# A change to a kernel

A Trainium2 kernel in Tile for eight cores. Each change is traced through the code before it is run; then its result is given, and at the end why.

## The inputs

From the reference program:

~~~python
kernel_name = 'mk_vit_tower_cls_d1_tok_img768_r4_4b7ce9'
~~~

The reference program's inputs, by name, type and shape, before any split over the cores:

~~~text
x: bfloat16 [64, 3, 224, 224]
cls_tok: bfloat16 [1, 1, 192]
L0_tok_W_lin: bfloat16 [192, 768]
L0_tok_b_lin: bfloat16 [192]
L0_tok_cls_token: bfloat16 [1, 192]
L0_attn_w_qkv: bfloat16 [576, 192]
L0_attn_w_proj: bfloat16 [192, 192]
L0_attn_b_proj: bfloat16 [192]
L0_ffn_w_in: bfloat16 [1024, 192]
L0_ffn_g_in: bfloat16 [192]
L0_ffn_w_out: bfloat16 [192, 512]
L0_ffn_g_out: bfloat16 [512]
~~~

## The kernel

This version passes the check below.

~~~python
import numpy as np
import ml_dtypes
import concourse.bass as bass
import concourse.tile as tile
from concourse import mybir
from concourse.libnrt import (
    PhysicalAddress,
    get_dma_mask_from_physical,
    logical_to_physical_core_id,
)
F32 = mybir.dt.float32
BF16 = mybir.dt.bfloat16
F16 = mybir.dt.float16
ACT = mybir.ActivationFunctionType
ALU = mybir.AluOpType
AX = mybir.AxisListType
NCORE = 8
NIMG = 8
T = 198
NTOK = NIMG * T
NT = 13
D = 192
HEADS = 12
M16 = 1536.0
LEAD = {"qkv": -0.42, "patch": 3.03, "emb": 0.63, "ffn": 2.23, "tern": 1.43}
NHS = 3
PAIR_US = 0.45
UPPEN = 0.8
PV_US = 0.13
PE_RATE = 1550.0
WEIGHT = {"DVE": 0.6, "ACT": 0.2, "Pool": 0.0}
def input_shard_spec():
    return {}
def _tables():
    ident = np.eye(128, dtype=np.float32)
    inv = 1.0 / 10000.0 ** (np.arange(0, 16, 2, dtype=np.float32) / 16.0)
    fr = np.arange(T, dtype=np.float32)[:, None] * inv[None, :]
    fr = np.repeat(fr, 2, axis=-1)
    blk = np.concatenate([np.cos(fr).T, np.sin(fr).T], 0)
    cs = np.tile(blk, (4, 1)).astype(np.float32)
    dup = np.zeros((128, 128), np.float32)
    for h in range(4):
        for a in range(32):
            for b in range(32):
                if a % 16 == b % 16:
                    dup[h * 32 + a, h * 32 + b] = 1.0
    sel = np.zeros((3, NTOK), np.float32)
    for i in range(NIMG):
        sel[0, i * T] = 1.0
        sel[1, i * T + 1] = 1.0
        sel[2, i * T + 2:(i + 1) * T] = 1.0
    r = np.arange(128)
    bmask = ((r[:, None] // 32 == r[None, :] // 32) & (r[None, :] % 32 < 16)).astype(np.float32)
    bf = np.concatenate([ident, dup, bmask], 1).astype(ml_dtypes.bfloat16)
    return bf, sel.astype(ml_dtypes.bfloat16), ident.astype(np.float16), cs
class Flow:
    LAT = 0.18
    def __init__(self, slots):
        self.free = dict(slots)
        self.threads = []
        self.busy = {}
        self.now = 0.0
        self.n = 0
        self.util = {}
    def spawn(self, gen, prio, at=None):
        th = {"gen": gen, "prio": prio, "ready": self.now if at is None else at, "req": None, "done": False, "rel": (), "seq": self.n}
        self.n += 1
        self.threads.append(th)
        return th
    def _advance(self, th):
        try:
            th["req"] = th["gen"].send(th.pop("choice", None))
        except StopIteration:
            th["done"] = True
            self.threads.remove(th)
    def run(self):
        while self.threads:
            moved = True
            while moved:
                moved = False
                for th in list(self.threads):
                    if th["ready"] <= self.now:
                        if th["rel"]:
                            for k in th["rel"]:
                                self.free[k] += 1
                            th["rel"] = ()
                            moved = True
                        if th["req"] is None:
                            self._advance(th)
                            moved = True
                        elif callable(th["req"]) and th["req"]():
                            th["req"] = None
                            moved = True
                order = sorted((t for t in self.threads if t["ready"] <= self.now and t["req"] is not None and not callable(t["req"])),
                               key=lambda t: (t["prio"], t["seq"]))
                for th in order:
                    eng, us, acq, rel = th["req"]
                    if any(self.free[k] < acq.count(k) for k in acq):
                        continue
                    ways = [(eng, us)] if isinstance(eng, str) else eng
                    eng, us = min(ways, key=lambda w: max(self.busy.get(w[0], 0.0), self.now) + w[1] + (WEIGHT.get(w[0], 0.0) if len(ways) > 1 else 0.0))
                    if self.busy.get(eng, 0.0) > self.now:
                        continue
                    th["choice"] = eng
                    for k in acq:
                        self.free[k] -= 1
                    self.busy[eng] = self.now + us
                    self.util.setdefault(eng, []).append((self.now, self.now + us))
                    th["ready"] = self.now + us + self.LAT
                    th["rel"] = rel
                    th["req"] = None
                    self._advance(th)
                    if th["done"]:
                        tail = {"gen": (_ for _ in ()), "prio": 0, "ready": th["ready"], "req": None, "done": False, "rel": rel, "seq": self.n}
                        self.threads.append(tail)
                    moved = True
                    break
            later = [t["ready"] for t in self.threads if t["ready"] > self.now]
            later += [b for b in self.busy.values() if b > self.now]
            if not later:
                assert not self.threads, [(t["prio"], t["req"]) for t in self.threads][:8]
                break
            self.now = min(later)
def S_(eng, *rest):
    if not isinstance(eng, str):
        rest = (0.0,) + rest
    us, acq, rel = (rest + ((), ()))[:3]
    return (eng, us, tuple(acq), tuple(rel))
def pe(n, cols):
    return n * max(cols, 40) / PE_RATE + 0.01
def act(cols):
    return 0.06 + cols * 0.000833
def dve(cols):
    return 0.07 + cols * 0.00104
def mover(n, bf=False):
    return [("ACT", act(n)), ("DVE", dve(n // 2 if bf else n))]
def mover2(n, bf=False):
    return [("DVE", dve(n // 2 if bf else n)), ("ACT", act(n))]
def rows(t):
    return min(128, NTOK - t * 128)
def kernel(tc, ins, outs):
    nc = tc.nc
    ins = {k: v[tuple(slice(None) for _ in v.shape)] for k, v in ins.items()}
    x = ins["x"]
    out = outs[0][:, :, :].flatten_outer_dims()
    tb, tsel, t16, tcs = _tables()
    tb_d = nc.inline_tensor(tb, name="tab_bf")
    sel_d = nc.inline_tensor(tsel, name="tab_sel")
    t16_d = nc.inline_tensor(t16, name="tab_f16")
    cs_d = nc.inline_tensor(tcs, name="tab_cs")
    recv = nc.dram_tensor("recv_rows", [(NCORE - 1) * NTOK, D], BF16)
    PIECES = [(0, 3), (3, 6), (6, 9), (9, 11), (11, 12), (12, 13)]
    with tc.tile_pool(name="const", bufs=1) as cp, \
            tc.tile_pool(name="patch", bufs=1) as xp, \
            tc.tile_pool(name="work", bufs=2) as wp, \
            tc.tile_pool(name="ffn", bufs=4) as fp, \
            tc.tile_pool(name="small", bufs=6) as sp, \
            tc.tile_pool(name="psum", bufs=1, space=bass.MemoryType.PSUM) as pp:
        TAGS = {"s": (1, 6144), "m": (5, 2048)}
        def bank(dt, name, tag):
            n, size = TAGS[tag]
            return pp.tile([128, size // mybir.dt.size(dt)], dt, tag=tag, bufs=n, name=name)
        def half(dt):
            return bank(dt, "ps_m", "m"), "m"
        def copy(eng, dst, src, add=None):
            if eng == "ACT":
                if add is None:
                    nc.scalar.copy(dst, src)
                else:
                    nc.scalar.activation(dst, src, ACT.Copy, bias=add)
            elif add is None:
                nc.vector.tensor_copy(dst, src)
            else:
                nc.vector.tensor_scalar(out=dst, in0=src, scalar1=add, scalar2=None, op0=ALU.add)
        PG = [(0, 3), (3, 6), (6, 8)]
        xg = [xp.tile([(b - a) * 42, 16 * 224], BF16, name=f"xg{g}") for g, (a, b) in enumerate(PG)]
        def load_x(g, eng):
            ia, ib = PG[g]
            eng.dma_start(out=xg[g][:], in_=x[bass.ds(first + ia, ib - ia)].rearrange("n c (py pi) w -> (n c py) (pi w)", pi=16))
        tabs = cp.tile([128, 384], BF16, name="tabs")
        wl = xp.tile([96, 2, 768], BF16, name="wl")
        wq = xp.tile([96, 6, D], BF16, name="wq")
        wpj = xp.tile([96, 2, D], BF16, name="wpj")
        wi = xp.tile([128, 8, D], BF16, name="wi")
        wo = xp.tile([96, 2, 512], BF16, name="wo")
        cs = cp.tile([128, T], F32, name="cs")
        id16 = cp.tile([128, 128], F16, name="id16")
        selw = cp.tile([128, D], BF16, name="selw")
        sel = cp.tile([128, NTOK], BF16, name="sel")
        wpT = cp.tile([97, 2, D], BF16, name="wpT")
        gin_b = cp.tile([128, D], BF16, name="gin_b")
        gout_b = cp.tile([128, 512], BF16, name="gout_b")
        nc.vector.memset(selw[:], 0.0)
        nc.vector.memset(sel[:], 0.0)
        def load_x0(ih):
            nc.sync.dma_start(
                out=xg[0][:, ih * 1792:(ih + 1) * 1792],
                in_=x[bass.ds(first, 3)].rearrange("n c (py pi) w -> (n c py) (pi w)", pi=16)[:, ih * 1792:(ih + 1) * 1792],
            )
        first = nc.sync.partition_id() * NIMG
        load_x0(0)
        load_x0(1)
        nc.scalar.dma_start(out=tabs[:], in_=tb_d[:, :])
        nc.scalar.dma_start(out=wl[:], in_=ins["L0_tok_W_lin"].rearrange("(a p) f -> p a f", p=96))
        nc.scalar.dma_start(out=selw[0:1, :], in_=ins["cls_tok"].flatten_outer_dims())
        nc.scalar.dma_start(out=selw[1:2, :], in_=ins["L0_tok_cls_token"])
        nc.scalar.dma_start(out=selw[2:3, :], in_=ins["L0_tok_b_lin"].unsqueeze(0))
        nc.scalar.dma_start(out=sel[0:3, :], in_=sel_d[:, :])
        nc.sync.dma_start(out=wq[:], in_=ins["L0_attn_w_qkv"].rearrange("(a p) f -> p a f", p=96))
        nc.sync.dma_start(out=cs[:], in_=cs_d[:, :])
        load_x(1, nc.sync)
        nc.sync.dma_start(out=wi[:], in_=ins["L0_ffn_w_in"].rearrange("(a p) f -> p a f", p=128))
        nc.sync.dma_start(out=wo[:], in_=ins["L0_ffn_w_out"].rearrange("(a p) f -> p a f", p=96))
        nc.sync.dma_start(out=id16[:], in_=t16_d[:, :])
        load_x(2, nc.sync)
        nc.sync.dma_start(out=wpj[:], in_=ins["L0_attn_w_proj"].rearrange("(a p) f -> p a f", p=96))
        nc.sync.dma_start(out=wpT[96:97, 1, :], in_=ins["L0_attn_b_proj"].unsqueeze(0))
        nc.sync.dma_start(out=gin_b[:], in_=ins["L0_ffn_g_in"].unsqueeze(0).broadcast_to((128, D)))
        nc.sync.dma_start(out=gout_b[:], in_=ins["L0_ffn_g_out"].unsqueeze(0).broadcast_to((128, 512)))
        ident = tabs[:, 0:128]
        dupm = tabs[:, 128:256]
        bmask = tabs[:, 256:384]
        ex = cp.tile([128, 4], F32, name="ex")
        nc.vector.memset(ex[:, 0:1], 0.5)
        nc.vector.memset(ex[:, 1:2], -0.5)
        nc.vector.memset(ex[:, 2:3], -4.0)
        ones_f = cp.tile([128, 128], F32, name="ones_f")
        nc.vector.memset(ones_f[:], 1.0)
        obuf = cp.tile([128, NT, D], BF16, name="obuf")
        d_all = cp.tile([128, NIMG, 24, 1], F32, name="d_all")
        shift = cp.tile([128, 1], F32, name="shift")
        flag = cp.tile([1, NCORE, 8], F32, name="flag")
        mine = cp.tile([1, 8], F32, name="mine")
        nc.vector.memset(flag[:], 0.0)
        xT = cp.tile([128, 6, NTOK], BF16, name="xT")
        for i in range(NIMG):
            nc.vector.memset(xT[:, :, i * T:i * T + 2], 0.0)
        zT = cp.tile([96, 2, NTOK], BF16, name="zT")
        h_all = cp.tile([128, NT, D], F32, name="h_all")
        attnT = cp.tile([97, 2, NTOK], BF16, name="attnT")
        va = [cp.tile([99, 2, HEADS, 17], BF16, name=f"va{s}") for s in range(3)]
        wlT = cp.tile([128, 6, D], BF16, name="wlT")
        wqk = cp.tile([96, 2, 768], BF16, name="wqk")
        wv = cp.tile([96, 2, D], BF16, name="wv")
        winT = cp.tile([96, 2, 1024], BF16, name="winT")
        woutT = cp.tile([128, 4, D], BF16, name="woutT")
        wsc = {}
        SLOTS = {"s": 1, "m": 5, "PT": 2, "qkv": 3, "xr": 3, "ffn": 4, "emb": 4}
        flow = Flow(SLOTS)
        done = set()
        def spawn(gen, prio, at=None):
            return flow.spawn(gen, prio, at)
        def join(*ths):
            return lambda: all(t["done"] for t in ths)
        def prep_wlin():
            for hf in range(2):
                yield S_("PE", pe(6, 96), ["s"])
                ps = bank(BF16, "ps_wl", "s")
                for j in range(3):
                    for a in range(2):
                        o = (j * 2 + a) * 96
                        nc.tensor.transpose(ps[:, o:o + 96], wl[:, a, (hf * 3 + j) * 128:(hf * 3 + j + 1) * 128], ident[:96, :96])
                e = yield S_(mover(576, True), [], ["s"])
                copy(e, wlT[:, hf * 3:hf * 3 + 3, :], ps[:, 0:576].rearrange("p (j f) -> p j f", j=3))
            done.add("wl")
        def prep_wqkv():
            for kc in range(2):
                yield S_("PE", pe(6, 96), ["s"])
                ps = bank(BF16, "ps_wq", "s")
                for a in range(6):
                    nc.tensor.transpose(ps[:96, a * 96:(a + 1) * 96], wq[:, a, kc * 96:(kc + 1) * 96], ident[:96, :96])
                src = ps[:96, 0:384].rearrange("p (h d) -> p h d", d=16)
                srcp = ps[:96, 0:384].rearrange("p (h i two) -> p h i two", i=8, two=2)
                dst = wqk[:, kc, :].rearrange("p (h e) -> p h e", e=32)
                dstp = wqk[:, kc, :].rearrange("p (h e i two) -> p h e i two", e=2, i=8, two=2)
                yield S_("ACT", act(384) + act(192))
                nc.scalar.copy(dst[:, :, 0:16], src)
                nc.scalar.activation(dstp[:, :, 1, :, 0], srcp[:, :, :, 1], ACT.Copy, scale=-1.0)
                yield S_("ACT", 2 * act(192), [], ["s"])
                nc.scalar.copy(dstp[:, :, 1, :, 1], srcp[:, :, :, 0])
                nc.scalar.copy(wv[:, kc, :], ps[:96, 384:576])
            done.add("wqkv")
        def prep_bound():
            yield lambda: "wqkv" in done
            rsum = cp.tile([128, 6], F32, name="rsum")
            for part in range(2):
                yield S_("PE", pe(6, 128), ["m"])
                ps = bank(F32, "ps_gram", "m")
                for j in range(3):
                    w = wqk[:, :, (part * 3 + j) * 128:(part * 3 + j + 1) * 128]
                    for kc in range(2):
                        nc.tensor.matmul(ps[:, j * 128:(j + 1) * 128], lhsT=w[:, kc, :], rhs=w[:, kc, :], start=(kc == 0), stop=(kc == 1))
                yield S_("DVE", 1.0, [], ["m"])
                gm = xp.tile([128, 3, 128], F32, name="gm")
                nc.vector.tensor_tensor(out=gm[:], in0=ps[:, 0:384].rearrange("p (j c) -> p j c", j=3), in1=bmask.unsqueeze(1).broadcast_to((128, 3, 128)), op=ALU.mult)
                nc.vector.tensor_reduce(out=rsum[:, part * 3:part * 3 + 3], in_=gm[:], axis=AX.X, op=ALU.add, apply_absolute_value=True)
            yield S_("DVE", 0.4)
            rmx = cp.tile([128, 2], F32, name="rmx")
            nc.vector.tensor_reduce(out=rmx[:, 0:1], in_=rsum[:], axis=AX.X, op=ALU.max)
            diag = xp.tile([128, 128], F32, name="diag")
            nc.vector.tensor_scalar(out=diag[:], in0=ident, scalar1=rmx[:, 0:1], scalar2=None, op0=ALU.mult)
            yield S_("PE", 0.5, ["m"])
            ps, mk = half(F32)
            nc.tensor.matmul(ps[:, 0:128], lhsT=ones_f[:], rhs=diag[:], start=True, stop=True)
            yield S_("DVE", 0.4, [], [mk])
            nc.vector.tensor_reduce(out=rmx[:, 1:2], in_=ps[:, 0:128], axis=AX.X, op=ALU.max)
            nc.vector.tensor_scalar(out=shift[:], in0=rmx[:, 1:2], scalar1=-48.0 * 1.03, scalar2=75.0, op0=ALU.mult, op1=ALU.add)
            nc.vector.tensor_scalar(out=shift[:], in0=shift[:], scalar1=0.0, scalar2=None, op0=ALU.min)
            yield S_("none", 0.0)
            done.add("bound")
        def prep_wproj():
            yield S_("PE", pe(4, 96), ["m"])
            ps, mk = half(BF16)
            for kc in range(2):
                for a in range(2):
                    o = kc * D + a * 96
                    nc.tensor.transpose(ps[:96, o:o + 96], wpj[:, a, kc * 96:(kc + 1) * 96], ident[:96, :96])
            e = yield S_(mover(384, True), [], [mk])
            copy(e, wpT[:96, :, :], ps[:96, 0:2 * D].rearrange("p (k f) -> p k f", k=2))
            done.add("wp")
        def prep_tern(name, w, P, nfree, total):
            n = nfree[0] * nfree[1]
            red = cp.tile([P, 1], F32, name="red" + name)
            junk = xp.tile([P] + nfree, BF16, name="junk" + name)
            yield S_("ACT", act(n) + 0.15)
            nc.scalar.activation(junk[:], w[:], ACT.Abs, accum_out=red[:])
            yield S_("PE", 0.3, ["m"])
            sm, mk = half(F32)
            nc.tensor.matmul(sm[:, 0:1], lhsT=ones_f[:P, :], rhs=red[:], start=True, stop=True)
            sd = cp.tile([128, 1], F32, name="sd" + name)
            sc = cp.tile([128, 1], F32, name="sc" + name)
            ws = cp.tile([128, 1], F32, name="ws" + name)
            yield S_("DVE", 0.3, [], [mk])
            nc.vector.tensor_scalar(out=sd[:], in0=sm[:, 0:1], scalar1=1.0 / total, scalar2=1e-5, op0=ALU.mult, op1=ALU.max)
            nc.vector.reciprocal(sc[:], sd[:])
            nc.vector.tensor_scalar(out=ws[:], in0=sd[:], scalar1=0.5e-5 if name == "i" else 1e-5, scalar2=None, op0=ALU.mult)
            wsc[name] = ws
            q16 = xp.tile([P] + nfree, F16, name="q16" + name)
            yield S_("Pool", 0.2 + n / 960.0)
            nc.gpsimd.tensor_scalar(out=q16[:], in0=w[:], scalar1=sc[:P], scalar2=M16, op0=ALU.mult, op1=ALU.add)
            yield S_("DVE", 0.1 + n / 3800.0)
            nc.vector.tensor_scalar(out=q16[:], in0=q16[:], scalar1=M16 - 1.0, scalar2=M16 + 1.0, op0=ALU.max, op1=ALU.min)
            if name == "i":
                for kc in range(2):
                    for hf in range(2):
                        yield S_("PE", pe(4, 128), ["m"])
                        ps, mk = half(F16)
                        for a in range(4):
                            nc.tensor.transpose(ps[:96, a * 128:(a + 1) * 128], q16[:, hf * 4 + a, kc * 96:(kc + 1) * 96], id16[:])
                        e = yield S_(mover2(512, True), [], [mk])
                        copy(e, winT[:, kc, hf * 512:(hf + 1) * 512], ps[:96, 0:512], -M16)
            else:
                for hf in range(2):
                    yield S_("PE", pe(4, 96), ["m"])
                    ps, mk = half(F16)
                    for j in range(2):
                        for a in range(2):
                            o = j * D + a * 96
                            jj = hf * 2 + j
                            nc.tensor.transpose(ps[:, o:o + 96], q16[:, a, jj * 128:(jj + 1) * 128], id16[:96, :96])
                    e = yield S_(mover2(384, True), [], [mk])
                    copy(e, woutT[:, hf * 2:hf * 2 + 2, :], ps[:, 0:384].rearrange("p (j f) -> p j f", j=2), -M16)
            done.add("w" + name)
        def patch_part(g, ih, ni=None):
            ia = PG[g][0]
            ni = ni or PG[g][1] - ia
            P = ni * 42
            eng = yield S_([("DVE", 0.55)] + ([("Pool", 1.65)] if g else []), ["xr"])
            xr = xp.tile([P, 14, 128], BF16, name="xr", tag="xr", bufs=3)
            (nc.gpsimd if eng == "Pool" else nc.vector).tensor_copy(
                xr[:].rearrange("p px (pi pj) -> p pi px pj", pj=16),
                xg[g][:P, ih * 1792:(ih + 1) * 1792].rearrange("p (pi px pj) -> p pi px pj", pi=8, px=14),
            )
            for ph in range(2):
                yield S_("PE", pe(7, P), ["m"], ["xr"] if ph else [])
                ps = bank(BF16, "ps_x", "m")
                for k in range(7):
                    nc.tensor.transpose(ps[:, k * P:(k + 1) * P], xr[:, ph * 7 + k, :], ident[:P, :P])
                pv = ps[:, 0:7 * P].rearrange("p (k n c y) -> p k n c y", k=7, n=ni, c=3)
                def evac(n, eng):
                    t0 = (ia + n) * T + 2
                    dst = xT[:, :, t0:t0 + 196].rearrange("p (c i) (y q) -> p c i q y", i=2, y=14)
                    d = dst[:, :, ih, ph * 7:ph * 7 + 7, :]
                    s = pv[:, :, n, :, :].rearrange("p k c y -> p c k y")
                    if eng == "ACT":
                        nc.scalar.copy(d, s)
                    else:
                        nc.vector.tensor_copy(d, s)
                def evac_th(n):
                    e = yield S_([("ACT", 0.3), ("DVE", 0.37)])
                    evac(n, e)
                ths = [spawn(evac_th(n), PRIO["patch", g], flow.now + pe(7, P) + 0.2) for n in range(ni)]
                yield join(*ths)
                yield S_("none", 0.0, [], ["m"])
            done.add(("patch", g, ih))
        def embed_tile(t):
            r = rows(t)
            t0 = t * 128
            need = [("patch", g, ih) for g in range(3) for ih in range(2) if PG[g][0] * T < t0 + r and PG[g][1] * T > t0]
            yield lambda: "wl" in done and all(k in done for k in need)
            yield S_("PE", pe(7, 192), ["m", "emb"])
            ps, mk = half(F32)
            nc.tensor.matmul(ps[:r, :D], lhsT=sel[:, t0:t0 + r], rhs=selw[:], start=True, stop=False)
            for j in range(6):
                nc.tensor.matmul(ps[:r, :D], lhsT=xT[:, j, t0:t0 + r], rhs=wlT[:, j, :], start=False, stop=(j == 5))
            h = h_all[:r, t, :]
            e = yield S_(mover(192), [], [mk])
            copy(e, h, ps[:r, :D])
            yield S_("DVE", 0.27)
            st = sp.tile([128, 6], F32, name="st1")
            nc.vector.bn_stats(st[:r], h)
            yield S_("DVE", 0.075)
            mv = sp.tile([128, 2], F32, name="mv1")
            nc.vector.bn_aggr(mv[:r], st[:r])
            yield S_("Pool", 0.15)
            u = sp.tile([128, 1], F32, name="u1")
            nc.gpsimd.tensor_scalar(out=u[:r], in0=mv[:r, 1:2], scalar1=1.0, scalar2=1e-5, op0=ALU.mult, op1=ALU.add)
            yield S_("Pool", 0.5)
            rs = sp.tile([128, 1], F32, name="rs1")
            nc.gpsimd.tensor_tensor(out=rs[:r], in0=u[:r], in1=ex[:r, 1:2], op=ALU.pow)
            e = yield S_([("DVE", 0.29), ("Pool", 1.1)])
            z = fp.tile([128, D], BF16, name="z", bufs=4)
            (nc.gpsimd if e == "Pool" else nc.vector).tensor_scalar(out=z[:r], in0=h, scalar1=mv[:r, 0:1], scalar2=rs[:r], op0=ALU.subtract, op1=ALU.mult)
            yield S_("PE", pe(2, 128), ["m"])
            pt, mk = half(BF16)
            for kc in range(2):
                nc.tensor.transpose(pt[:96, kc * 128:kc * 128 + r], z[:r, kc * 96:(kc + 1) * 96], ident[:r, :r])
            e = yield S_(mover2(256, True), [], [mk, "emb"])
            copy(e, zT[:, :, t0:t0 + r], pt[:96, 0:256].rearrange("p (k q) -> p k q", k=2)[:, :, :r])
            done.add(("z", t))
        qe, ke = {}, {}
        def qkv_part(g, j):
            c0 = g * T
            qk, kd = qkvt[g]
            yield S_("PE", pe(4, T), ["m"])
            ps, mk = half(F32)
            for a in range(2):
                for kc in range(2):
                    nc.tensor.matmul(ps[:, a * T:(a + 1) * T], lhsT=wqk[:, kc, (a * 3 + j) * 128:(a * 3 + j + 1) * 128], rhs=zT[:, kc, c0:c0 + T], start=(kc == 0), stop=(kc == 1))
            yield S_("DVE", 0.48, [], [mk])
            nc.vector.tensor_tensor(out=qk[:, j], in0=ps[:, 0:2 * T].rearrange("p (a t) -> p a t", a=2), in1=cs[:].unsqueeze(1).broadcast_to((128, 2, T)), op=ALU.mult)
            yield S_("PE", pe(1, T), ["m"])
            ps, mk = half(F32)
            nc.tensor.matmul(ps[:, :T], lhsT=dupm, rhs=qk[:, j, 1], start=True, stop=True)
            e = yield S_(mover(T), [], [mk])
            copy(e, kd[:, j, :], ps[:, :T])
            yield S_("none", 0.0)
            done.add(("qk", g, j))
        qkvt = {}
        def qkv_group(g):
            need = [("z", t) for t in range(NT) if t * 128 < (g + 1) * T]
            yield lambda: "wqkv" in done and all(k in done for k in need)
            yield S_("none", 0.0, ["qkv"])
            qk = wp.tile([128, 3, 2, T], BF16, name="qk", bufs=3)
            kd = wp.tile([128, 3, T], BF16, name="kd", bufs=3)
            qkvt[g] = (qk, kd)
            qe[g], ke[g] = qk[:, :, 0, :], kd
            ths = [spawn(qkv_part(g, j), PRIO["qkv", g]) for j in range(3)]
            yield join(*ths)
        def attn_image(i):
            g = i
            need = [("z", t) for t in range(NT) if t * 128 < (i + 1) * T]
            yield lambda: ("qk", g, 0) in done
            yield S_("none", 0.0, ["PT"])
            PT = wp.tile([99, HEADS, 2, T], BF16, name="PT")
            v_ = va[i % 3]
            expd = set()
            def scores(h0):
                yield lambda: "bound" in done and all(("qk", g, c) in done for c in (h0 // 4, (h0 + 2) // 4))
                yield S_("PE", PAIR_US, ["s"], ["qkv"] if h0 + 3 == HEADS else [])
                s_ps = bank(F32, "ps_s", "s")
                for hf in range(2):
                    for k in range(3):
                        h = h0 + k
                        b = 32 * (h % 4)
                        nc.tensor.matmul(
                            s_ps[:99, k * 512 + hf * T:k * 512 + (hf + 1) * T],
                            lhsT=ke[g][b:b + 32, h // 4, hf * 99:hf * 99 + 99],
                            rhs=qe[g][b:b + 32, h // 4, :],
                            start=True, stop=True,
                        )
                yield S_("ACT", 0.15 + act(1188), [], ["s"])
                nc.scalar.activation(
                    PT[:, h0:h0 + 3].rearrange("p h a q -> p h (a q)"),
                    s_ps[:99, :].rearrange("p (k c) -> p k c", k=3)[:, :, 0:2 * T],
                    ACT.Exp, scale=0.25, bias=shift[:99, :],
                )
                yield S_("none", 0.0)
                expd.update(range(h0, h0 + 3))
            for h in range(0, HEADS, NHS):
                spawn(scores(h), PRIO["attn", i])
            yield S_("PE", pe(4, 192), ["m"])
            ps, mk = half(F32)
            for hf in range(2):
                c0 = i * T + hf * 99
                for kc in range(2):
                    nc.tensor.matmul(ps[:99, hf * D:(hf + 1) * D], lhsT=zT[:, kc, c0:c0 + 99], rhs=wv[:, kc, :], start=(kc == 0), stop=(kc == 1))
            e = yield S_(mover(384), [], [mk])
            copy(e, v_[:, :, :, 0:16], ps[:99, 0:2 * D].rearrange("p (a h d) -> p a h d", a=2, d=16))
            pv = None
            for h0 in range(0, HEADS, NHS):
                yield lambda: all(h in expd for h in range(h0, h0 + NHS))
                yield S_("PE", PV_US * NHS + 0.05, ["m"] if pv is None else [])
                if pv is None:
                    pv, mkv = half(F32)
                for h in range(h0, h0 + NHS):
                    for qt in range(2):
                        o = qt * 204 + h * 17
                        for hf in range(2):
                            nc.tensor.matmul(pv[:, o:o + 17], lhsT=PT[:, h, hf, qt * 70:qt * 70 + 128], rhs=v_[:, hf, h, :], start=(hf == 0), stop=(hf == 1))
            yield S_("DVE", 0.09)
            pvv = pv[:, 0:408].rearrange("p (h e) -> p h e", e=17)
            at = wp.tile([128, 2, D], BF16, name="at")
            R = wp.tile([128, 24, 1], F32, name="R")
            den = d_all[:, i]
            nc.vector.tensor_scalar(out=den, in0=pvv[:, :, 16:17], scalar1=1e-30, scalar2=None, op0=ALU.max)
            yield S_("DVE", 0.27)
            nc.vector.reciprocal(R[:], den)
            yield S_("DVE", 0.47, [], [mkv, "PT"])
            nc.vector.tensor_tensor(out=at[:].rearrange("p a (h d) -> p (a h) d", d=16), in0=pvv[:, :, 0:16], in1=R[:].broadcast_to((128, 24, 16)), op=ALU.mult)
            yield S_("PE", pe(4, 128), ["m"])
            pt, mk = half(BF16)
            for kc in range(2):
                for qt in range(2):
                    o = (kc * 2 + qt) * 128
                    nc.tensor.transpose(pt[:96, o:o + 128], at[:, qt, kc * 96:(kc + 1) * 96], ident[:])
            ptv = pt[:96, 0:512].rearrange("p (k a q) -> p k a q", k=2, a=2)
            e = yield S_(mover2(198, True))
            copy(e, attnT[:96, :, i * T:i * T + 99], ptv[:, :, 0, 0:99])
            e = yield S_(mover2(198, True), [], [mk])
            copy(e, attnT[:96, :, i * T + 99:(i + 1) * T], ptv[:, :, 1, 29:128])
            yield S_("none", 0.0)
            done.add(("attn", i))
        def attn_max(i):
            q_t, kd = qe[i], ke[i]
            v_ = va[0]
            for hf in range(2):
                yield S_("PE", 0.1, ["m"])
                ps, mk = half(F32)
                c0 = i * T + hf * 99
                for kc in range(2):
                    nc.tensor.matmul(ps[:99, :D], lhsT=zT[:, kc, c0:c0 + 99], rhs=wv[:, kc, :], start=(kc == 0), stop=(kc == 1))
                yield S_("ACT", 0.1, [], [mk])
                nc.scalar.copy(v_[:, hf, :, 0:16], ps[:99, :D].rearrange("p (h d) -> p h d", d=16))
            at = wp.tile([128, 2, D], BF16, name="at")
            for qt in range(2):
                for h in range(HEADS):
                    b = 32 * (h % 4)
                    yield S_("PE", 0.1, ["s"])
                    s_ps = bank(F32, "ps_s", "s")
                    nc.tensor.matmul(s_ps[:, :T], lhsT=q_t[b:b + 32, h // 4, qt * 70:qt * 70 + 128], rhs=kd[b:b + 32, h // 4, :], start=True, stop=True)
                    nmx = sp.tile([128, 1], F32, name="nmx", bufs=2)
                    den = sp.tile([128, 1], F32, name="den", bufs=2)
                    P_ = wp.tile([128, T], BF16, name="P_", bufs=1)
                    PT_ = wp.tile([99, 2, 128], BF16, name="PT_", bufs=1)
                    nc.vector.tensor_reduce(out=nmx[:], in_=s_ps[:, :T], axis=AX.X, op=ALU.max)
                    nc.vector.tensor_scalar(out=nmx[:], in0=nmx[:], scalar1=-0.25, scalar2=None, op0=ALU.mult)
                    yield S_("ACT", 0.1, [], ["s"])
                    nc.scalar.activation(P_[:], s_ps[:, :T], ACT.Exp, scale=0.25, bias=nmx[:], accum_out=den[:])
                    yield S_("PE", 0.1, ["m"])
                    pt, mk = half(BF16)
                    for hf in range(2):
                        nc.tensor.transpose(pt[:99, hf * 128:(hf + 1) * 128], P_[:, hf * 99:hf * 99 + 99], ident[:])
                    yield S_("DVE", 0.1, [], [mk])
                    nc.vector.tensor_copy(PT_[:], pt[:99, 0:256].rearrange("p (k q) -> p k q", k=2))
                    yield S_("PE", 0.1, ["m"])
                    po, mk = half(F32)
                    for hf in range(2):
                        nc.tensor.matmul(po[:, 0:16], lhsT=PT_[:, hf, :], rhs=v_[:, hf, h, 0:16], start=(hf == 0), stop=(hf == 1))
                    yield S_("DVE", 0.1, [], [mk])
                    nc.vector.reciprocal(den[:], den[:])
                    nc.vector.tensor_scalar(out=at[:, qt, h * 16:(h + 1) * 16], in0=po[:, 0:16], scalar1=den[:], scalar2=None, op0=ALU.mult)
                yield S_("PE", 0.1, ["m"])
                pt, mk = half(BF16)
                for kc in range(2):
                    nc.tensor.transpose(pt[:96, kc * 128:(kc + 1) * 128], at[:, qt, kc * 96:(kc + 1) * 96], ident[:])
                yield S_("DVE", 0.1, [], [mk])
                a0 = 0 if qt == 0 else 29
                nc.vector.tensor_copy(attnT[:96, :, i * T + qt * 99:i * T + qt * 99 + 99], pt[:96, 0:256].rearrange("p (k q) -> p k q", k=2)[:, :, a0:a0 + 99])
        def ffn_tile(t):
            r = rows(t)
            t0 = t * 128
            prio = PRIO["ffn", t]
            need = [("attn", i) for i in range(NIMG) if i * T < t0 + r and (i + 1) * T > t0] + ["wp", "wi", "wo"]
            yield lambda: all(k in done for k in need)
            yield S_("PE", pe(2, 192), ["m", "ffn"])
            wsc_i, wsc_o = wsc["i"], wsc["o"]
            ps, mk = half(F32)
            nc.tensor.matmul(ps[:r, :D], lhsT=attnT[:96, 0, t0:t0 + r], rhs=wpT[:96, 0, :], start=True, stop=False)
            nc.tensor.matmul(ps[:r, :D], lhsT=attnT[:97, 1, t0:t0 + r], rhs=wpT[:97, 1, :], start=False, stop=True)
            yield S_("DVE", 0.27, [], [mk])
            h1 = fp.tile([128, D], F32, name="h1")
            nc.vector.tensor_tensor(out=h1[:r], in0=ps[:r, :D], in1=h_all[:r, t, :], op=ALU.add)
            yield S_("DVE", 0.27)
            st = sp.tile([128, 6], F32, name="st2")
            nc.vector.bn_stats(st[:r], h1[:r])
            yield S_("DVE", 0.075)
            mv = sp.tile([128, 2], F32, name="mv2")
            nc.vector.bn_aggr(mv[:r], st[:r])
            u = sp.tile([128, 1], F32, name="u2")
            tcc = sp.tile([128, 2], F32, name="tcc")
            def side1():
                yield S_("Pool", 0.15)
                nc.gpsimd.tensor_scalar(out=u[:r], in0=mv[:r, 1:2], scalar1=1e-10 * (1 + 1e-6), scalar2=1e-21, op0=ALU.mult, op1=ALU.add)
                yield S_("Pool", 0.66)
                nc.gpsimd.tensor_tensor(out=tcc[:r], in0=u[:r].broadcast_to((r, 2)), in1=ex[:r, 0:2], op=ALU.pow)
            s1 = spawn(side1(), prio, flow.now + 0.075 + Flow.LAT)
            yield S_("DVE", 0.33)
            hc = fp.tile([128, D], F32, name="hc")
            nc.vector.scalar_tensor_tensor(out=hc[:r], in0=h1[:r], scalar=mv[:r, 0:1], in1=gin_b[:r], op0=ALU.subtract, op1=ALU.mult)
            yield S_("DVE", 0.27)
            A = sp.tile([128, 1], F32, name="A1")
            nc.vector.tensor_reduce(out=A[:r], in_=hc[:r], axis=AX.X, op=ALU.max, apply_absolute_value=True)
            yield join(s1)
            yield S_("DVE", 0.13)
            Bs = sp.tile([128, 1], F32, name="Bs")
            nc.vector.tensor_scalar(out=Bs[:r], in0=A[:r], scalar1=tcc[:r, 0:1], scalar2=1.0 / 127.0, op0=ALU.max, op1=ALU.mult)
            hb = sp.tile([128, 1], F32, name="hb")
            b4 = sp.tile([128, 1], F32, name="b4")
            w2 = sp.tile([128, 1], F32, name="w2")
            def side2():
                yield S_("DVE", 0.19)
                nc.vector.tensor_scalar(out=hb[:r], in0=Bs[:r], scalar1=tcc[:r, 1:2], scalar2=wsc_i[:r], op0=ALU.mult, op1=ALU.mult)
            def side3():
                yield S_("Pool", 0.5)
                nc.gpsimd.tensor_tensor(out=b4[:r], in0=hb[:r], in1=ex[:r, 2:3], op=ALU.pow)
                yield S_("Pool", 0.18)
                nc.gpsimd.tensor_scalar(out=w2[:r], in0=b4[:r], scalar1=4e-16 / 16.0, scalar2=1e30, op0=ALU.mult, op1=ALU.min)
            s2 = spawn(side2(), prio + 0.01, flow.now + 0.13 + Flow.LAT)
            yield S_("DVE", 0.075)
            rB = sp.tile([128, 1], F32, name="rB")
            nc.vector.reciprocal(rB[:r], Bs[:r])
            e = yield S_([("DVE", 0.23), ("Pool", 0.4)])
            q1 = fp.tile([128, D], F16, name="q1")
            (nc.gpsimd if e == "Pool" else nc.vector).tensor_scalar(out=q1[:r], in0=hc[:r], scalar1=rB[:r], scalar2=M16, op0=ALU.mult, op1=ALU.add)
            yield S_("PE", pe(2, 128), ["m"])
            pt, mk = half(F16)
            for kc in range(2):
                nc.tensor.transpose(pt[:96, kc * 128:kc * 128 + r], q1[:r, kc * 96:(kc + 1) * 96], id16[:r, :r])
            e = yield S_(mover2(256, True), [], [mk])
            q1T = fp.tile([96, 2, 128], BF16, name="q1T")
            copy(e, q1T[:, :, :r], pt[:96, 0:256].rearrange("p (k q) -> p k q", k=2)[:, :, :r], -M16)
            yield join(s2)
            s3 = spawn(side3(), prio)
            yield S_("PE", pe(4, 512), ["m", "m"])
            gt = bank(F32, "ps_gt", "m")
            up = bank(F32, "ps_up", "m")
            for kc in range(2):
                nc.tensor.matmul(gt[:r, :], lhsT=q1T[:, kc, :r], rhs=winT[:, kc, 512:1024], start=(kc == 0), stop=(kc == 1))
            for kc in range(2):
                nc.tensor.matmul(up[:r, :], lhsT=q1T[:, kc, :r], rhs=winT[:, kc, 0:512], start=(kc == 0), stop=(kc == 1))
            yield S_("ACT", act(512) + 0.1)
            th = fp.tile([128, 512], F32, name="th")
            nc.scalar.activation(th[:r], gt[:r, :], ACT.Tanh, scale=hb[:r])
            yield S_("DVE", 0.6, [], ["m"])
            y1 = fp.tile([128, 512], F32, name="y1")
            nc.vector.scalar_tensor_tensor(out=y1[:r], in0=th[:r], scalar=1.0, in1=gt[:r, :], op0=ALU.add, op1=ALU.mult)
            e = yield S_([("DVE", 0.6), ("ACT", 0.49 + UPPEN)], [], ["m"])
            y2 = fp.tile([128, 512], F32, name="y2")
            if e == "ACT":
                ups = fp.tile([128, 512], F32, name="ups", bufs=2)
                nc.scalar.copy(ups[:r], up[:r, :])
                yield S_("Pool", 1.1)
                nc.gpsimd.tensor_tensor(out=y2[:r], in0=y1[:r], in1=ups[:r], op=ALU.mult)
            else:
                nc.vector.tensor_tensor(out=y2[:r], in0=y1[:r], in1=up[:r, :], op=ALU.mult)
            y3 = th
            A2 = sp.tile([128, 1], F32, name="A2")
            def side4():
                e = yield S_([("Pool", 1.1), ("DVE", 0.6)])
                (nc.gpsimd if e == "Pool" else nc.vector).tensor_tensor(out=y3[:r], in0=y2[:r], in1=gout_b[:r], op=ALU.mult)
                yield S_("DVE", 0.6)
                nc.vector.tensor_reduce(out=A2[:r], in_=y3[:r], axis=AX.X, op=ALU.max, apply_absolute_value=True)
            s4 = spawn(side4(), prio, flow.now + (1.1 if e == "ACT" else 0.6) + Flow.LAT)
            yield S_("ACT", 0.62)
            sq = fp.tile([128, 512], BF16, name="sq", bufs=2)
            SS = sp.tile([128, 1], F32, name="SS")
            nc.scalar.activation(sq[:r], y2[:r], ACT.Square, accum_out=SS[:r])
            yield join(s3)
            yield S_("DVE", 0.13)
            u2 = sp.tile([128, 1], F32, name="u3")
            nc.vector.tensor_scalar(out=u2[:r], in0=SS[:r], scalar1=1e-10 / 512.0, scalar2=w2[:r], op0=ALU.mult, op1=ALU.add)
            yield S_("Pool", 0.66)
            tc2 = sp.tile([128, 2], F32, name="tc2")
            nc.gpsimd.tensor_tensor(out=tc2[:r], in0=u2[:r].broadcast_to((r, 2)), in1=ex[:r, 0:2], op=ALU.pow)
            yield join(s4)
            yield S_("DVE", 0.13)
            Bs2 = sp.tile([128, 1], F32, name="Bs2")
            nc.vector.tensor_scalar(out=Bs2[:r], in0=A2[:r], scalar1=tc2[:r, 0:1], scalar2=1.0 / 127.0, op0=ALU.max, op1=ALU.mult)
            gam = sp.tile([128, 1], F32, name="gam")
            def side5():
                yield S_("DVE", 0.19)
                nc.vector.tensor_scalar(out=gam[:r], in0=Bs2[:r], scalar1=tc2[:r, 1:2], scalar2=wsc_o[:r], op0=ALU.mult, op1=ALU.mult)
            s5 = spawn(side5(), prio + 0.01, flow.now + 0.13 + Flow.LAT)
            yield S_("DVE", 0.075)
            rB2 = sp.tile([128, 1], F32, name="rB2")
            nc.vector.reciprocal(rB2[:r], Bs2[:r])
            e = yield S_([("Pool", 0.66), ("DVE", 0.45)])
            q2 = fp.tile([128, 512], F16, name="q2")
            (nc.gpsimd if e == "Pool" else nc.vector).tensor_scalar(out=q2[:r], in0=y3[:r], scalar1=rB2[:r], scalar2=M16, op0=ALU.mult, op1=ALU.add)
            yield S_("PE", pe(4, 128), ["m"])
            pt2, mk = half(F16)
            for j in range(4):
                nc.tensor.transpose(pt2[:, j * 128:j * 128 + r], q2[:r, j * 128:(j + 1) * 128], id16[:r, :r])
            e = yield S_(mover(512, True), [], [mk])
            q2T = fp.tile([128, 4, 128], BF16, name="q2T")
            copy(e, q2T[:, :, :r], pt2[:, 0:512].rearrange("p (j q) -> p j q", j=4)[:, :, :r], -M16)
            yield S_("PE", pe(4, 192), ["m"])
            po, mk = half(F32)
            for j in range(4):
                nc.tensor.matmul(po[:r, :D], lhsT=q2T[:, j, :r], rhs=woutT[:, j, :], start=(j == 0), stop=(j == 3))
            yield join(s5)
            yield S_("DVE", 0.33, [], [mk, "ffn"])
            nc.vector.scalar_tensor_tensor(out=obuf[:r, t, :], in0=po[:r, :D], scalar=gam[:r], in1=h1[:r], op0=ALU.mult, op1=ALU.add)
            yield S_("none", 0.0)
            done.add(("out", t))
        recv_v = recv[:, :]
        def rrows(s, a, b):
            if b == NT:
                return None
            return recv_v[s * NTOK + a * 128:s * NTOK + b * 128, :].rearrange("(t p) f -> p t f", p=128)
        def splits(a, b):
            if b == NT:
                return ([(a, 12)] if a < 12 else []) + [(12, 13)]
            return [(a, b)]
        with tc.collective(replica_groups=[list(range(8))], shared_outs=[recv_v, flag[:]], sems=len(PIECES) + 1) as cc:
            def send(p):
                a, b = PIECES[p]
                for arm in tc.SwitchCoreId([mybir.EngineType.Pool]):
                    r = arm.logical % 8
                    root = logical_to_physical_core_id(arm.logical - r, arm.node_id_4)
                    if r == 0:
                        if p == 0:
                            cc.wait_entry_barrier(synchronizes=[])
                        tot = 0
                        for s in range(1, 8):
                            src = logical_to_physical_core_id(arm.logical + s, arm.node_id_4)
                            tot += get_dma_mask_from_physical(src, root).bit_count()
                        cc.wait_inc(cc.sems[p], tot * len(splits(a, b)), acquire=[recv_v])
                        if p == len(PIECES) - 1:
                            cc.wait_inc(cc.sems[p + 1], tot, acquire=[flag[:]])
                    else:
                        pa = PhysicalAddress.from_phys(root)
                        base = (r - 1) * NTOK
                        if p == len(PIECES) - 1:
                            cc.remote_dma(
                                flag[:, r, :], mine[:],
                                remote_sem=cc.sems[p + 1], pid=pa.pnc, routing_id=pa.rid,
                                dma_engine_mask=get_dma_mask_from_physical(arm.pa.phys, root),
                            )
                        for (ta, tb_) in splits(a, b):
                            if ta == 12:
                                k = rows(12)
                                dst = recv_v[base + 1536:base + 1536 + k, :]
                                src_ap = obuf[:k, 12, :]
                            else:
                                dst = recv_v[base + ta * 128:base + tb_ * 128, :].rearrange("(t p) f -> p t f", p=128)
                                src_ap = obuf[:, ta:tb_, :]
                            cc.remote_dma(
                                dst, src_ap,
                                remote_sem=cc.sems[p], pid=pa.pnc, routing_id=pa.rid,
                                dma_engine_mask=get_dma_mask_from_physical(arm.pa.phys, root),
                            )
            def store_piece(p):
                a, b = PIECES[p]
                e = min(b * 128, NTOK)
                for arm in tc.SwitchCoreId([mybir.EngineType.SP]):
                    if arm.logical % 8 == 0:
                        nc.sync.dma_start(
                            out=out[NTOK:, :].rearrange("(s t) f -> s t f", t=NTOK)[:, a * 128:e, :],
                            in_=recv_v.rearrange("(s t) f -> s t f", t=NTOK)[:, a * 128:e, :],
                        )
                for (ta, tb_) in splits(a, b):
                    if ta == 12:
                        nc.scalar.dma_start(out=out[1536:NTOK, :], in_=obuf[:rows(12), 12, :])
                    else:
                        nc.scalar.dma_start(out=out[ta * 128:tb_ * 128, :].rearrange("(t p) f -> p t f", p=128), in_=obuf[:, ta:tb_, :])
            PRIO = {}
            for i in range(NIMG):
                PRIO["attn", i] = float(i)
                PRIO["qkv", i] = i - LEAD["qkv"]
            for g in range(3):
                PRIO["patch", g] = PG[g][0] - LEAD["patch"]
            for t in range(NT):
                PRIO["emb", t] = t * 128 // T - LEAD["emb"]
                PRIO["ffn", t] = ((t * 128 + rows(t) - 1) // T) + LEAD["ffn"]
            def misc():
                yield S_("Pool", 1.5)
                nc.gpsimd.memset(attnT[96:97, 1, :], 1.0)
                for v_ in va:
                    yield S_("Pool", 0.4)
                    nc.gpsimd.memset(v_[:], 1.0)
            def checker():
                yield lambda: all(("attn", i) in done for i in range(NIMG))
                yield S_("DVE", 0.4)
                lim = sp.tile([128, 2], F32, name="lim", bufs=1)
                nc.vector.tensor_reduce(out=lim[:, 0:1], in_=d_all[:].rearrange("p i a e -> p (i a e)"), axis=AX.X, op=ALU.min)
                nc.vector.tensor_scalar(out=lim[:, 1:2], in0=lim[:, 0:1], scalar1=1e-25, scalar2=None, op0=ALU.is_ge)
                yield S_("PE", 0.2, ["m"])
                ps, mk = half(F32)
                nc.tensor.matmul(ps[0:1, 0:1], lhsT=ones_f[:, 0:1], rhs=lim[:, 1:2], start=True, stop=True)
                yield S_("DVE", 0.2, [], [mk])
                nc.vector.memset(mine[:], 0.0)
                nc.vector.tensor_scalar(out=mine[:, 0:1], in0=ps[0:1, 0:1], scalar1=-1.0, scalar2=128.0, op0=ALU.mult, op1=ALU.add)
                yield S_("none", 0.0)
                done.add("check")
            def sender(p):
                a, b = PIECES[p]
                yield lambda: all(("out", t) in done for t in range(a, b)) and (p < len(PIECES) - 1 or "check" in done)
                yield S_("Pool", 0.8)
                send(p)
                store_piece(p)
            spawn(prep_wlin(), -4.0, 5.5)
            spawn(prep_wqkv(), -2.5, 9.0)
            spawn(misc(), -5.0)
            spawn(checker(), 20.0)
            spawn(prep_bound(), -2.2)
            for g in range(3):
                for ih in range(2):
                    spawn(patch_part(g, ih), PRIO["patch", g], (4.2 + 1.4 * ih, 10.0, 14.5)[g])
            spawn(prep_wproj(), LEAD["tern"], 16.0)
            spawn(prep_tern("i", wi, 128, [8, D], 1024 * D), LEAD["tern"], 16.0)
            spawn(prep_tern("o", wo, 96, [2, 512], 512 * D), LEAD["tern"], 16.0)
            for t in range(NT):
                spawn(embed_tile(t), PRIO["emb", t])
            for g in range(NIMG):
                spawn(qkv_group(g), PRIO["qkv", g])
            for i in range(NIMG):
                spawn(attn_image(i), PRIO["attn", i])
            for t in range(NT):
                spawn(ffn_tile(t), PRIO["ffn", t])
            for p in range(len(PIECES)):
                spawn(sender(p), 50.0 + p)
            ET = mybir.EngineType
            with tc.manual_schedule(engines={ET.PE, ET.Activation, ET.DVE, ET.Pool}):
                flow.run()
        tot = cp.tile([1, 1], F32, name="tot")
        toti = cp.tile([1, 1], mybir.dt.int32, name="toti")
        nc.vector.tensor_tensor(out=mine[:], in0=mine[:], in1=flag[:, 1, :], op=ALU.add)
        for r in range(2, NCORE):
            nc.vector.tensor_tensor(out=mine[:], in0=mine[:], in1=flag[:, r, :], op=ALU.add)
        nc.vector.tensor_reduce(out=tot[:], in_=mine[:], axis=AX.X, op=ALU.add)
        nc.vector.tensor_copy(toti[:], tot[:])
        redo = nc.values_load(toti[:], min_val=0, max_val=2048)
        with tc.If(redo != 0):
            nc.vector.memset(attnT[:96, :, :], 0.0)
            nc.vector.memset(zT[:], 0.0)
            nc.vector.memset(xT[:], 0.0)
            with tc.For_i(0, NCORE * NIMG, 1) as img:
                nc.sync.dma_start(out=xg[0][:42, :], in_=x[bass.ds(img, 1)].rearrange("n c (py pi) w -> (n c py) (pi w)", pi=16))
                flow = Flow(SLOTS)
                done.clear()
                done.update({"bound", "wl", "wqkv", "wp", "wi", "wo", ("attn", 1)})
                def image():
                    yield join(*[flow.spawn(patch_part(0, ih, 1), 0.0) for ih in range(2)])
                    yield join(*[flow.spawn(embed_tile(t), 0.0) for t in range(2)])
                    yield join(flow.spawn(qkv_group(0), 0.0))
                    yield join(flow.spawn(attn_max(0), 0.0))
                    done.add(("attn", 0))
                    yield join(*[flow.spawn(ffn_tile(t), 0.0) for t in range(2)])
                flow.spawn(image(), 0.0)
                flow.run()
                nc.sync.dma_start(out=out[bass.ds(img * T, 128), :], in_=obuf[:, 0, :])
                nc.sync.dma_start(out=out[bass.ds(img * T + 128, T - 128), :], in_=obuf[:T - 128, 1, :])
~~~

## The check

Each version is built for the chip and then run in the instruction-level simulator with its race detector on. The run must end, and the outputs must be finite and agree with the reference within bounds. A version can fail by a data race, a semaphore race, a deadlock, NaN or inf, wrong values, a read of memory that it has not written, or a refusal by the build. The simulator fills memory that was never written with NaN and refuses most reads of bytes that still belong to an earlier tile. Tile gives a tile its slot at its first write; tiles of one tag take their slots in the order in which the code first writes them, while other ready work may be reordered; a deadlock over slots is found when the kernel is built.

## Change 1, to the kernel above

~~~diff
--- before.py
+++ after.py
@@ -197,7 +197,8 @@
                 out=xg[0][:, ih * 1792:(ih + 1) * 1792],
                 in_=x[bass.ds(first, 3)].rearrange("n c (py pi) w -> (n c py) (pi w)", pi=16)[:, ih * 1792:(ih + 1) * 1792],
             )
-        first = nc.sync.partition_id() * NIMG
+        first8 = nc.sync.partition_id()
+        first = first8 * NIMG
         load_x0(0)
         load_x0(1)
         nc.scalar.dma_start(out=tabs[:], in_=tb_d[:, :])
@@ -764,8 +765,8 @@
             def store_piece(p):
                 a, b = PIECES[p]
                 e = min(b * 128, NTOK)
-                for arm in tc.SwitchCoreId([mybir.EngineType.SP]):
-                    if arm.logical % 8 == 0:
+                for arm in tc.Switch({mybir.EngineType.SP: first8}, n=8):
+                    if arm == 0:
                         nc.sync.dma_start(
                             out=out[NTOK:, :].rearrange("(s t) f -> s t f", t=NTOK)[:, a * 128:e, :],
                             in_=recv_v.rearrange("(s t) f -> s t f", t=NTOK)[:, a * 128:e, :],
~~~

### Trace

1. Hunk one splits `first = nc.sync.partition_id() * NIMG` into `first8 = nc.sync.partition_id()` and `first = first8 * NIMG`. It touches an SP value only; no buffer, bank, tag or shape changes. Hunk two, in `store_piece`, replaces `tc.SwitchCoreId([mybir.EngineType.SP])` by `tc.Switch({mybir.EngineType.SP: first8}, n=8)`, and the test `arm.logical % 8 == 0` by `arm == 0`. It guards one SP DMA from `recv_v` to `out[NTOK:, :]`, run for each of six pieces.

2. Is `first` still the same number? On core 0 it is 0*8 = 0, on core 3 it is 24, on core 7 it is 56. `load_x0` reads `bass.ds(first, 3)`, so core 7 starts at image 56; `load_x(2)` reads from 56+6 = 62, two images, ending at 64 of 64. The addresses are the old ones.

3. Is `first8` defined before its reads, and visible in `store_piece`? It is assigned in the body of `kernel`, before the first `load_x0(0)`. `store_piece` is a nested function called from `sender` during `flow.run()`, and closes over it. Nothing in the code rebinds `first8`. The later `flow = Flow(SLOTS)` rebinding concerns another name. The name resolves.

4. Is the value on the right engine? `first8` comes from `nc.sync`, and the switch maps `mybir.EngineType.SP` to it; the sync queue is SP. No other engine needs the selector, because the only instruction in the arm is `nc.sync.dma_start`. The `nc.scalar.dma_start` stores follow outside the loop, at the indentation of `for (ta, tb_) in splits(a, b)`, and run on every core as before.

5. Could the value go stale between the first loads and the last piece? The risk is a register rewritten after a value was built straight from it. Here `first8` is the returned value of `partition_id()`, the same source that `first` used across `load_x0`, `load_x(1)` and `load_x(2)`, and no printed line writes a register under it. The multiplication makes a new expression and does not alter its operand.

6. Does arm 0 select the same core as `arm.logical % 8 == 0`? The group is `list(range(8))`, and the receiver in `send` is `r = arm.logical % 8` equal to 0. The partition id supplies image offsets 0, 8, ..., 56, and sender r puts its rows at `(r - 1) * NTOK`, which the store places at `out[NTOK:]` in that order. Correct output therefore already requires partition id r to be rank r. Ids 0 to 7 fit `n=8`; arm 0 is core 0.

7. What type has `arm`? The internals of `tc.Switch` are not printed. If it yields the case index, `arm == 0` is true in one of eight trips. A Python comparison with an object would be false and leave `out[NTOK:]` unwritten, but the `n=8` form and the absence of any attribute point to an index. No printed line contradicts that.

8. Is the read of `recv_v` still ordered after the arrival? For p=0 core 0 executes `cc.wait_inc(cc.sems[p], tot * len(splits(a, b)), acquire=[recv_v])` on Pool, then `store_piece(0)` traces the SP read of `recv_v`. The dependency runs through the tensor access history, which the changed header does not carry. For p=3, rows 1152 to 1408, the same pair stands; for p=5, `splits(12, 13)` has one entry and the wait counts `tot`. `send(p)` still precedes `store_piece(p)`, and the Pool switch in `send` is untouched.

9. Do conditional increments get out of step on cores 1 to 7? The old switch also gave cores 1 to 7 an empty SP arm and core 0 the one with the DMA, so the shape of the control flow on each core is the same. In the redo part, SP stores to `out` come after these stores in trace order and touch the same DRAM tensor, so they are still tracked.

10. Does the scheduling context refuse it? `manual_schedule` names PE, Activation, DVE and Pool; SP lies outside it, as with the old SP-only switch. No SBUF, PSUM or collective semaphore is added.

11. Nothing found breaks order or values. The riskiest access is the guarded read of `recv_v` on SP; it is closed by `acquire=[recv_v]` in `send(p)`, traced before it. The residual doubt is the unprinted `tc.Switch`. The forecast is a pass.

Verdict before the run: it passes the check (chance of passing: 77 in 100).

### Result

The version passed the check.

## Why change 1 passed

A near version produced NaN or inf:

~~~text
concourse.bass_interp.WorkerFailure: Worker process crashed during simulation: 2 (exit code 1), 3 (exit code 1), 5 (exit code 1), 6 (exit code 1)
Worker 2 raised bass_rust.NonfiniteError: recv_rows has 516096 nan elements, 100%
(The other workers' errors are in this exception's `raised`, and on stderr.)
~~~

From that version to this one:

~~~diff
--- before.py
+++ after.py
@@ -198,5 +198,6 @@
                 in_=x[bass.ds(first, 3)].rearrange("n c (py pi) w -> (n c py) (pi w)", pi=16)[:, ih * 1792:(ih + 1) * 1792],
             )
-        first = nc.sync.partition_id() * NIMG
+        first8 = nc.sync.partition_id()
+        first = first8 * NIMG
         load_x0(0)
         load_x0(1)
@@ -765,8 +766,10 @@
                 a, b = PIECES[p]
                 e = min(b * 128, NTOK)
-                nc.sync.dma_start(
-                    out=out[NTOK:, :].rearrange("(s t) f -> s t f", t=NTOK)[:, a * 128:e, :],
-                    in_=recv_v.rearrange("(s t) f -> s t f", t=NTOK)[:, a * 128:e, :],
-                )
+                for arm in tc.Switch({mybir.EngineType.SP: first8}, n=8):
+                    if arm == 0:
+                        nc.sync.dma_start(
+                            out=out[NTOK:, :].rearrange("(s t) f -> s t f", t=NTOK)[:, a * 128:e, :],
+                            in_=recv_v.rearrange("(s t) f -> s t f", t=NTOK)[:, a * 128:e, :],
+                        )
                 for (ta, tb_) in splits(a, b):
                     if ta == 12:
~~~

The place most likely to break is the guard on the read of `recv_v`. Only the core with `r == 0` announces arrivals there, through `cc.wait_inc(cc.sems[p], tot * len(splits(a, b)), acquire=[recv_v])`; the other seven only send. So only that core's reads of `recv_v` are held until rows have landed, and only its `recv_rows` is ever filled.

The changed lines keep the read on that core: `for arm in tc.Switch({mybir.EngineType.SP: first8}, n=8)` with `if arm == 0`. `first = first8 * NIMG` gives partition id 0 the first images, and the store puts the senders' rows behind the receiver's own, so a correct `out` needs partition id 0 to be rank 0. The read follows the join of the switch in `send`, so on core 0 it waits for the count of piece p, traced just before by `send(p)`.

The near version issued the same `nc.sync.dma_start` with no guard. On the other cores nothing writes `recv_rows`, and the simulator fills such memory with NaN: worker 2 stopped with "recv_rows has 516096 nan elements, 100%". That count is 2688 by 192, the elements that one core's store reads for a piece of three tiles (7 senders by 384 rows); pieces 0, 1 and 2 all have that size, and it likely was the first store. The deciding rule comes from the code's acquire and the check's NaN fill.

On a chip. No chip run of this version is shown, and a pass in the simulator leaves that open.

The trace in hindsight. The forecast was right. Steps 6 and 8 decided it: arm 0 is the receiver, and its read is traced after the announced count. Step 8 is loose in saying that core 0 "executes" the wait: `cc.wait_inc` by default executes nothing and makes this core's later reads and writes of `recv_v` wait; the order it concluded still holds. Its row range for p=3, 1152 to 1408, recounts correctly from (9, 11). Step 7 rested on the unprinted `tc.Switch`; the result, with `out` matching the reference, settles that `arm` compares as an index. The doubt in step 5 about a stale value is settled for the simulator. The trace never named what an unguarded read would meet on cores 1 to 7, NaN in `recv_rows`.

To carry over. When a per-core guard around a read of a receive buffer is rewritten, and no other core's copy of that buffer is written, check that the new selector picks exactly the core that announces the arrivals with `acquire=` on it.
